# Two graph-attention layers, each followed by a routed mixture of experts

A Trainium2 kernel in raw Bass, and a series of changes to it. Each change is traced through the code, then its result is given.

The kernel works on 64 tiles of 128 x 128 in 16 groups of four, and its rounds run the stages of different groups at once, offset by `LEAD`. The sync and scalar queues load the data, TensorE does the transposes and matmuls into PSUM, and ScalarE, VectorE and Pool share the norms, softmaxes and residuals. For the six experts of the first layer the routing weights are transposed into `wrow`, stored to the scratch `w_dram`, and loaded back broadcast over all partitions into `wide_w`, which `weigh` multiplies into the hidden activations. The third expert bias is added by one matmul of `wrows`, which holds the weights in a high and a low part, against `b3x`, made from `b3`. Counted semaphores order producers and consumers, in the rounds with thresholds that grow with the group number.

## The inputs

The reference program's inputs, by name, type and shape:

~~~text
x: float32 [64, 128, 128]
adj: int32 [64, 128, 128]
L0_gnn_W: float32 [128, 128]
L0_gnn_a: float32 [256]
L0_ffn_router_w1: float32 [128, 64]
L0_ffn_router_b1: float32 [64]
L0_ffn_router_w2: float32 [64, 6]
L0_ffn_router_b2: float32 [6]
L0_ffn_expert_w1: float32 [6, 128, 128]
L0_ffn_expert_b1: float32 [6, 128]
L0_ffn_expert_w2: float32 [6, 128, 128]
L0_ffn_expert_b2: float32 [6, 128]
L0_ffn_expert_w3: float32 [6, 128, 128]
L0_ffn_expert_b3: float32 [6, 128]
L1_gnn_W: float32 [128, 128]
L1_gnn_a: float32 [256, 1]
L1_ffn_Wr: float32 [128, 8]
L1_ffn_br: float32 [8]
L1_ffn_W1: float32 [8, 128, 256]
L1_ffn_b1: float32 [8, 256]
L1_ffn_W2: float32 [8, 256, 128]
L1_ffn_b2: float32 [8, 128]
L1_ffn_gamma: float32 [128]
L1_ffn_beta: float32 [128]
~~~

## The kernel

This version passes the check below. Parts that the changes do not touch are left out, as marked.

~~~python
import concourse.bass as bass
from concourse import mybir
F32 = mybir.dt.float32
F32R = mybir.dt.float32r
BF16 = mybir.dt.bfloat16
I32 = mybir.dt.int32
U32 = mybir.dt.uint32
ALU = mybir.AluOpType
ACT = mybir.ActivationFunctionType
AX = mybir.AxisListType.X
P = 128
NG = 64
GG = 4
N = NG // GG
GW = GG * P
E0 = 6
RH = 64
E1 = 8
FF = 256
FC = FF // P
SLOPE = 0.2
EPS = 1e-5
MASKED = -5.0e9
LIFT = 2.0 ** 120
JUST_BELOW = -1e-30
CAPACITY = float(-(-NG * P * 5 // (4 * E1)))
SLOTS = 6
ROUTE = 14
SLOT = 2 * GG
STRIDE = 172
WIDE = P + 2
KW = GG * E0
KB = 64 + KW
LEAD = {"norm0": 3, "attn0": 2, "route": 1, "experts": 0, "attn1": -1, "pool": -2}
def need(eng, sem, value):
    if not isinstance(value, int) or value > 0:
        eng.wait_ge(sem, value)
def settle(eng, sem, value=1):
    eng.wait_ge(sem, value)
def cols(g):
    return bass.ds(g * GW, GW)
def tiles(ap):
    return ap.rearrange("p (t d) -> p t d", t=GG)
def per_tile(ap):
    return ap.unsqueeze(2).broadcast_to([P, GG, P])
def norm_stage(nc, name):
    st = {}
    st["stats"] = nc.alloc_sbuf_tensor(name + "_stats", [P, GG, 6], F32)
    st["turn"] = nc.alloc_sbuf_tensor(name + "_turn", [P, 1], F32)
    st["mv"] = nc.alloc_sbuf_tensor(name + "_mean_var", [P, GG, 2], F32)
    st["vare"] = nc.alloc_sbuf_tensor(name + "_var_eps", [P, GG], F32)
    st["rstd"] = nc.alloc_sbuf_tensor(name + "_rstd", [P, GG], F32)
    st["stats_ready"] = nc.alloc_semaphore(name + "_stats_ready")
    st["var_ready"] = nc.alloc_semaphore(name + "_var_ready")
    st["vare_ready"] = nc.alloc_semaphore(name + "_vare_ready")
    st["shift"] = nc.alloc_sbuf_tensor(name + "_shift", [P, GG], F32)
    st["shift0"] = nc.alloc_sbuf_tensor(name + "_shift0", [P, GG], F32)
    st["rstd_ready"] = nc.alloc_semaphore(name + "_rstd_ready")
    st["shift_step"] = nc.alloc_semaphore(name + "_shift_step")
    st["xn_ready"] = nc.alloc_semaphore(name + "_xn_ready")
    st["scaled"] = nc.alloc_semaphore(name + "_scaled")
    return st
def norm_measure(st, v, src, g, moments_used):
    for t in range(GG):
# ... lines 65 to 72 left out
def norm_root(st, p, eps, minus_half, g, rstd_used):
    p.wait_ge(st["var_ready"], g + 1)
    p.tensor_tensor(st["vare"][:, :], st["mv"][:, :, 1], eps[:, :], ALU.add).then_inc(st["vare_ready"], 1)
    p.wait_ge(st["vare_ready"], g + 1)
    need(p, rstd_used, g)
    p.tensor_tensor(st["rstd"][:, :], st["vare"][:, :], minus_half[:, :], ALU.pow).then_inc(st["rstd_ready"], 1)
def norm_shift(st, p, minus_one, g):
    p.wait_ge(st["rstd_ready"], g + 1)
    p.tensor_tensor(st["shift0"][:, :], st["mv"][:, :, 0], st["rstd"][:, :], ALU.mult).then_inc(st["shift_step"], 1)
    p.wait_ge(st["shift_step"], 2 * g + 1)
    p.tensor_tensor(st["shift"][:, :], st["shift0"][:, :], minus_one[:, :], ALU.mult)\
        .then_inc(st["shift_step"], 1)
def norm_apply_act(st, a, dst, src, g):
    a.wait_ge(st["shift_step"], 2 * g + 2)
    for t in range(GG):
        last = a.activation(dst(t), src(t), ACT.Identity, bias=st["shift"][:, t:t + 1],
                            scale=st["rstd"][:, t:t + 1])
    last.then_inc(st["xn_ready"], 1)
def norm_apply(st, v, dst, src, g):
    v.wait_ge(st["rstd_ready"], g + 1)
    for t in range(GG):
        last = v.tensor_scalar(dst(t), src(t), st["mv"][:, t, 0:1], st["rstd"][:, t:t + 1],
                               ALU.subtract, ALU.mult)
    last.then_inc(st["xn_ready"], 1)
def norm_apply_pool(st, p, dst, src, const_ready, g):
    settle(p, const_ready)
    p.wait_ge(st["rstd_ready"], g + 1)
    p.tensor_tensor(tiles(dst), tiles(src), per_tile(st["rstd"][:, :]), ALU.mult).then_inc(st["scaled"], 1)
    settle(p, const_ready)
    p.wait_ge(st["scaled"], g + 1)
    p.wait_ge(st["shift_step"], 2 * g + 2)
    p.tensor_tensor(tiles(dst), tiles(dst), per_tile(st["shift"][:, :]), ALU.add).then_inc(st["xn_ready"], 1)
def attn_stage(nc, name, bank, parts):
    st = {}
    def sb(what, cols=GW, dt=F32):
        return nc.alloc_sbuf_tensor(name + "_" + what, [P, cols], dt)
    def sem(what):
        return nc.alloc_semaphore(name + "_" + what)
# ... lines 111 to 119 left out
    st["wh"] = nc.alloc_sbuf_tensor(name + "_wh", [P, GG, P + 4], F32)
    st["src"] = sb("src", P, BF16)
    st["rest"] = nc.alloc_sbuf_tensor(name + "_rest", [P, GG, 2], F32)
# ... lines 123 to 151 left out
def scores_of(st):
    return st["wh"][:, :, P + 1:P + 3]
def part_of(st, q):
    return st["src"][:, :].rearrange("p (w t k) -> p t w k", w=2, t=GG)[:, :, :, q]
def attn_pe_transpose_x(st, pe, ident, src, g, source_ready, value):
    pe.wait_ge(source_ready, value)
    need(pe, st["y_ready"], g)
    for t in range(GG):
        last = pe.transpose(st["bank"][:, t * P:(t + 1) * P], src[:, t * P:(t + 1) * P], ident[:, :])
    last.then_inc(st["xT_done"], 1)
def attn_pe_project(st, pe, g):
    pe.wait_ge(st["xT_ready"], g + 1)
    for t in range(GG):
        last = pe.matmul(st["part"](t)[:, 0:WIDE], st["xT"][:, t * P:(t + 1) * P], st["wc"][:, :],
                         start=True, stop=True, skip_group_check=True)
    last.then_inc(st["wh_done"], 1)
def attn_pe_rows(st, pe, identb, g):
    pe.wait_ge(st["split_step"], 4 * g + 4)
    pe.transpose(st["bank"].bitcast(BF16)[:, 0:P], st["src"][:, :], identb[:, :]).then_inc(st["rows_done"], 1)
# ... lines 171 to 179 left out
def attn_pe_transpose_probs(st, pe, ident, g):
    pe.wait_ge(st["pr_ready"], g + 1)
    for t in range(GG):
        last = pe.transpose(st["bank"][:, t * P:(t + 1) * P], st["pr"][:, t * P:(t + 1) * P], ident[:, :])
    last.then_inc(st["prT_done"], 1)
def attn_pe_aggregate(st, pe, g):
    pe.wait_ge(st["prT_ready"], g + 1)
    for t in range(GG):
        s = slice(t * P, (t + 1) * P)
        last = pe.matmul(st["part"](t)[:, 0:P + 1], st["prT"][:, s], st["wh"][:, t, 0:P + 1],
                         start=True, stop=True, skip_group_check=True)
    last.then_inc(st["agg_done"], 1)
def attn_act_xT(st, a, g):
    a.wait_ge(st["xT_done"], g + 1)
    need(a, st["wh_done"], g)
    a.activation(st["xT"][:, :], st["bank"][:, :], ACT.Copy).then_inc(st["xT_ready"], 1)
def attn_act_rows(st, a, g):
    a.wait_ge(st["rows_done"], g + 1)
    need(a, st["z_done"], g)
    a.activation(st["rows"][:, :], st["bank"].bitcast(BF16)[:, 0:P], ACT.Copy).then_inc(st["rows_ready"], 1)
def attn_act_z(st, a, g):
    a.wait_ge(st["z_done"], g + 1)
    need(a, st["elu_ready"], g)
    a.activation(st["lk"][:, :], st["bank"][:, :], ACT.Copy).then_inc(st["z_ready"], 1)
# ... lines 204 to 211 left out
def attn_act_prT(st, a, g):
    a.wait_ge(st["prT_done"], g + 1)
    need(a, st["x_ready"], g)
    a.activation(st["prT"][:, :], st["bank"][:, :], ACT.Copy).then_inc(st["prT_ready"], 1)
def attn_act_elu(st, a, g):
    a.wait_ge(st["y_ready"], g + 1)
    a.activation(st["lk"][:, :], st["y"][:, :], ACT.Exp).then_inc(st["yexp_ready"], 1)
    a.wait_ge(st["yexp_ready"], g + 1)
    a.activation(st["lk"][:, :], st["lk"][:, :], ACT.Relu, bias=1.0, scale=-1.0).then_inc(st["yneg_ready"], 1)
# ... lines 221 to 228 left out
def attn_dve_max(st, v, g):
    v.wait_ge(st["z_ready"], g + 1)
    v.scalar_tensor_tensor(st["lk"][:, :], st["lk"][:, :], SLOPE, st["lk"][:, :], ALU.mult, ALU.max)\
        .then_inc(st["lk_ready"], 1)
    v.wait_ge(st["lk_ready"], g + 1)
    need(v, st["pr_ready"], g)
    v.tensor_reduce(st["nm"][:, :], tiles(st["lk"][:, :]), AX, ALU.max, negate=True).then_inc(st["nm_ready"], 1)
def attn_dve_y(st, v, g):
    v.wait_ge(st["agg_done"], g + 1)
    v.reciprocal(st["rsum"][:, :], st["parts"][:, :, 0]).then_inc(st["rsum_ready"], 1)
    v.wait_ge(st["rsum_ready"], g + 1)
    v.tensor_tensor(tiles(st["y"][:, :]), st["parts"][:, :, 1:P + 1], per_tile(st["rsum"][:, :]), ALU.mult)\
        .then_inc(st["y_ready"], 1)
def attn_dve_elu(st, v, g):
    v.wait_ge(st["yneg_ready"], g + 1)
    v.scalar_tensor_tensor(st["prT"][:, :], st["lk"][:, :], -1.0, st["y"][:, :], ALU.mult, ALU.max)\
        .then_inc(st["elu_ready"], 1)
def attn_pool_split(st, p, zero, g):
# ... lines 247 to 254 left out
    p.tensor_tensor(part_of(st, 2), st["rest"][:, :, :], part_of(st, 1), ALU.subtract).then_inc(st["split_step"], 1)
def attn_pool_residual(st, p, x, src, const_ready, g):
    settle(p, const_ready)
    p.wait_ge(st["elu_ready"], g + 1)
    p.tensor_tensor(x[:, cols(g)], src, st["prT"][:, :], ALU.add).then_inc(st["x_ready"], 1)
def build(nc, A, out):
    def sb(name, shape, dt=F32):
        return nc.alloc_sbuf_tensor(name, shape, dt)
    def sem(name):
        return nc.alloc_semaphore(name)
    bank = [nc.alloc_psum_tensor("bank%d" % b, [P, GW], F32)[:, :] for b in range(4)]
    wide = nc.alloc_psum_tensor("wide", [P, 4 * GW], F32)
# ... lines 267 to 269 left out
    at1_parts = wide[:, 2 * GW - P - 40:2 * GW - P - 40 + GG * STRIDE]
    const_ready = sem("const_ready")
    x = sb("x", [P, NG * P])
    shift3 = sb("shift3", [P, NG])
# ... lines 274 to 309 left out
    b2 = sb("b2", [P, E0])
    b3 = sb("b3", [KB, P])
    b3h = sb("b3h", [KB, P], F32R)
    b3l = sb("b3l", [KB, P])
    b3x = sb("b3x", [KB, GG, P], F32R)
    wrow = sb("wrow", [KW, P])
    wrows = sb("wrows", [KB, P], F32R)
    wide_w = sb("wide_w", [P, E0, GW])
    h1 = sb("h1", [P, 2, GW])
    h2 = sb("h2", [P, 2, GW])
# ... lines 320 to 334 left out
    qrc = sb("qrc", [P, GG])
    wgt = sb("wgt", [P, E0, GG])
    W2 = sb("W2", [P, E1, FF])
    msum = sb("msum", [P, NG])
# ... lines 339 to 357 left out
    w_dram = nc.dram_tensor("w_scratch", (2, E0, GW), F32).ap()
    br_dram = nc.dram_tensor("br_scratch", (3, (E1 * FC + E1) * P), BF16).ap()
# ... lines 360 to 368 left out
    adj_loaded = sem("adj_loaded")
    small_loaded = sem("small_loaded")
    early_loaded = sem("early_loaded")
    late_loaded = sem("late_loaded")
    const_step = sem("const_step")
    wT_done = sem("wT_done")
    wT_ready = sem("wT_ready")
    wa_done = sem("wa_done")
    wa_ready = sem("wa_ready")
    wc_done = sem("wc_done")
    wc_ready = sem("wc_ready")
    spread_step = sem("spread_step")
    level_ready = sem("level_ready")
    b3_zero = sem("b3_zero")
    ones_ready = sem("ones_ready")
    split_step = sem("split_step")
    mask_ready = sem("mask_ready")
    r_xnT_done = sem("r_xnT_done")
    xnTh_ready = sem("xnTh_ready")
    xnTl_ready = sem("xnTl_ready")
    rh_done = sem("rh_done")
    rh_ready = sem("rh_ready")
    lg_done = sem("lg_done")
    lg_ready = sem("lg_ready")
    route_step = sem("route_step")
    pe0_ready = sem("pe0_ready")
    pq_ready = sem("pq_ready")
    wrow_done = sem("wrow_done")
    wrow_ready = sem("wrow_ready")
    wrow_high = sem("wrow_high")
    wrow_low = sem("wrow_low")
    w_stored = sem("w_stored")
    w_loaded = [sem("w_loaded%d" % e) for e in range(E0)]
    l1_done = sem("l1_done")
    l2_done = sem("l2_done")
    l3_done = sem("l3_done")
    h1_ready = sem("h1_ready")
    h2_ready = sem("h2_ready")
    h2w_ready = sem("h2w_ready")
    x_experts_ready = sem("x_experts_ready")
    p_xnT_done = sem("p_xnT_done")
    xnT3_ready = sem("xnT3_ready")
    res_normed = sem("res_normed")
    head_pe = sem("head_pe")
    head_act = sem("head_act")
    head_dve = sem("head_dve")
    head_diag = sem("head_diag")
    gw_ready = sem("gw_ready")
    gidx_ready = sem("gidx_ready")
    br_step = sem("br_step")
    brow_zero = sem("brow_zero")
    br_stored = sem("br_stored")
    brow_loaded = sem("brow_loaded")
    w1_loaded = [sem("w1_loaded%d" % q) for q in range(SLOT)]
    mixed = sem("mixed")
    up_done = sem("up_done")
    gelu_ready = sem("gelu_ready")
    down_done = sem("down_done")
    xb_ready = sem("xb_ready")
    sum_ready = sem("sum_ready")
    scaled_ready = sem("scaled_ready")
    fin_ready = sem("fin_ready")
    stored = [sem("stored%d" % q) for q in range(2)]
    EARLY = 16 * 6
    SMALL = 16 * 19
    LATE = 16 * 8
# ... lines 435 to 442 left out
    def chosen(engine, first, count):
        return nc.values_load_multi_w_load_instructions(
            gidx[0:1, bass.ds(first * 2, 2 * count)], engines=(engine,), min_val=0, max_val=E1 - 1,
            skip_runtime_bounds_check_because="clamped to these bounds where gidx is written")[1]
    def live(stage, i0, shift=0):
        return 0 <= i0 + LEAD[stage] + shift < N
    def newest(i, i0, stage):
        lead = LEAD[stage] + 1
        if isinstance(i, int):
            return max(0, min(i + lead, N))
        return i + lead
    with nc.Block() as block:
        @block.sync
        def _(sp):
            xg = A["x"].rearrange("(g t) p d -> g p t d", t=GG)
            ag = A["adj"].rearrange("(g t) p d -> g p t d", t=GG)
            def load_late():
                w2d = A["L1_ffn_W2"].rearrange("e (c f) d -> f e c d", c=FC)
                for c in range(FC):
                    sp.dma_start(W2[:, :, c * P:(c + 1) * P], w2d[:, :, c, :]).then_inc(late_loaded, 16)
                sp.dma_start(brsrc[0:E1 * FC, :], A["L1_ffn_b1"].rearrange("e (c p) -> (e c) p", c=FC)).then_inc(late_loaded, 16)
                sp.dma_start(brsrc[E1 * FC:, :], A["L1_ffn_b2"]).then_inc(late_loaded, 16)
                sp.dma_start(wr[:, :], A["L1_ffn_Wr"]).then_inc(late_loaded, 16)
                sp.dma_start(br[:, :], A["L1_ffn_br"].partition_broadcast(NG)).then_inc(late_loaded, 16)
                sp.dma_start(gamma[:, :], A["L1_ffn_gamma"].partition_broadcast(P)).then_inc(late_loaded, 16)
                sp.dma_start(beta[:, :], A["L1_ffn_beta"].partition_broadcast(P)).then_inc(late_loaded, 16)
            def load(g, par):
                settle(sp, const_ready)
                need(sp, x_loaded, 16 * g)
                sp.dma_start(tiles(x[:, cols(g)]), xg[g] if isinstance(g, int) else
                             xg[bass.ds(g, 1)].rearrange("a p t d -> p (a t) d")).then_inc(x_loaded, 16)
                settle(sp, const_ready)
                need(sp, xin_loaded, 16 * g)
                need(sp, at0["xT_done"], g - 1)
                sp.dma_start(tiles(xin[:, par, :]), xg[g] if isinstance(g, int) else
                             xg[bass.ds(g, 1)].rearrange("a p t d -> p (a t) d")).then_inc(xin_loaded, 16)
                settle(sp, const_ready)
                need(sp, adj_loaded, 16 * g)
                need(sp, mask_ready, g - 1)
                sp.dma_start(tiles(adj_in[:, par, :]), ag[g] if isinstance(g, int) else
                             ag[bass.ds(g, 1)].rearrange("a p t d -> p (a t) d")).then_inc(adj_loaded, 16)
            sp.dma_start(at0["w"][:, 0:P], A["L0_gnn_W"]).then_inc(early_loaded, 16)
            sp.dma_start(at1["w"][:, 0:P], A["L1_gnn_W"]).then_inc(early_loaded, 16)
            def weights(g, par):
                settle(sp, const_ready)
                need(sp, h2w_ready, (g - 1) * E0 + 1)
                settle(sp, const_ready)
                sp.wait_ge(wrow_ready, g + 1)
                sp.dma_start(w_dram[par].rearrange("e (t p) -> (e t) p", p=P), wrow[:, :]).then_inc(w_stored, 16)
                settle(sp, const_ready)
                sp.wait_ge(w_stored, 16 * g + 16)
                for e in range(E0):
                    if e > 0:
                        settle(sp, const_ready)
                        need(sp, h2w_ready, (g - 1) * E0 + e + 1)
                    sp.dma_start(wide_w[:, e, :], w_dram[par, e].partition_broadcast(P)).then_inc(w_loaded[e], 16)
            load(0, 0)
            load(1, 1)
            load_late()
            def body(i, i0):
                if i0 >= 2 - LEAD["norm0"] and live("norm0", i0):
                    load(i + 3, (i0 + 1) % 2)
                if live("route", i0):
                    weights(i + 1, (i0 + 1) % 2)
            rounds(sp, body)
            sp.wait_ge(br_step, 4)
            sp.dma_start(br_dram.rearrange("q (a p) -> a q p", p=P), brpart[:, :, :]).then_inc(br_stored, 16)
            sp.wait_ge(br_stored, 16)
            sp.wait_ge(brow_zero, 3)
            cut = E1 * FC * P
            sp.dma_start(b1row[0:3, :, :].rearrange("q e f -> q (e f)"), br_dram[:, 0:cut]).then_inc(brow_loaded, 16)
            sp.dma_start(b2row[0:3, :, :].rearrange("q e f -> q (e f)"), br_dram[:, cut:]).then_inc(brow_loaded, 16)
            def load_w1(g, par):
                picked = chosen(mybir.EngineType.SP, GG * g, GG)
                for t in range(GG):
                    slot = GG * par + t
                    need(sp, up_done, GG * g + t + 1 - SLOT)
                    for k in range(2):
                        sp.dma_start(w1c[:, slot, k, :], A["L1_ffn_W1"][bass.ds(picked[2 * t + k], 1)]
                                     .rearrange("a d f -> d (a f)")).then_inc(w1_loaded[slot], 16)
            sp.wait_ge(gidx_ready, 1)
            for g in range(2):
                load_w1(g, g)
            with sp.Fori(2, N - 1, 2) as g:
                load_w1(g, 0)
                load_w1(g + 1, 1)
        @block.gpsimd
        def _(p):
            p.memset(b3[:, :], 0.0).then_inc(b3_zero, 1)
            p.memset(ident[:, :], 0.0).then_inc(const_step, 1)
            p.memset(identb[:, :], 0.0).then_inc(const_step, 1)
            p.memset(centre[:, :], -1.0 / P).then_inc(const_step, 1)
            p.wait_ge(const_step, 3)
            for m in (ident, identb):
                p.affine_select(out=m[:, :], in_=m[:, :], compare_op=ALU.not_equal, fill=1.0, base=0,
                                pattern=[[-1, P]], channel_multiplier=1).then_inc(const_ready, 1)
            p.affine_select(out=centre[:, :], in_=centre[:, :], compare_op=ALU.not_equal, fill=1.0 - 1.0 / P, base=0,
                            pattern=[[-1, P]], channel_multiplier=1).then_inc(const_ready, 1)
            p.memset(minus_half[:, :], -0.5).then_inc(const_ready, 1)
            p.memset(eps[:, :], EPS).then_inc(const_ready, 1)
            p.memset(minus_one[:, :], -1.0).then_inc(const_ready, 1)
            p.memset(ones[:, :], 1.0).then_inc(const_ready, 1)
            p.memset(zero[:, :, :], 0.0)
            p.memset(at0["wh"][:, :, 0:1], 1.0).then_inc(ones_ready, 1)
            p.memset(at1["wh"][:, :, 0:1], 1.0).then_inc(ones_ready, 1)
            p.memset(at0["src"][:, :], 0.0).then_inc(spread_step, 1)
            p.memset(at1["src"][:, :], 0.0).then_inc(spread_step, 1)
            p.memset(spread[:, :, :, :], 0.0).then_inc(spread_step, 1)
            for q in range(3):
                p.wait_ge(spread_step, 3 + q)
                p.affine_select(out=spread[:, :, :, :].rearrange("p w t d -> p (w t) d"),
                                in_=spread[:, :, :, :].rearrange("p w t d -> p (w t) d"),
                                compare_op=ALU.not_equal, fill=1.0, base=-q,
                                pattern=[[-16, 2 * GG], [0, P]], channel_multiplier=1).then_inc(spread_step, 1)
            def later_constants():
                p.memset(level[:, :, :], JUST_BELOW).then_inc(const_step, 1)
                p.memset(tilemark[:, :, :], 0.0).then_inc(const_step, 1)
                p.memset(wrows[:, :].bitcast(F32), 0.0).then_inc(const_step, 1)
                p.wait_ge(const_step, 6)
                p.affine_select(out=level[:, :, :], in_=level[:, :, :], compare_op=ALU.is_gt, fill=0.0, base=0,
                                pattern=[[1, E0], [-1, E0]], channel_multiplier=0).then_inc(level_ready, 1)
                p.affine_select(out=tilemark[:, :, :], in_=tilemark[:, :, :], compare_op=ALU.not_equal, fill=1.0,
                                base=0, pattern=[[-1, GG], [-GG, P // GG]], channel_multiplier=1)\
                    .then_inc(const_step, 1)
                p.memset(onesb[:, :], 1.0).then_inc(brow_zero, 1)
                p.memset(b1row[:, :, :], 0.0).then_inc(brow_zero, 1)
                p.memset(b2row[:, :, :], 0.0).then_inc(brow_zero, 1)
            def body(i, i0):
                if live("attn0", i0):
                    attn_pool_split(at0, p, zero, i + 2)
                if live("route", i0):
                    norm_root(rn, p, eps, minus_half, i + 1, rn["xn_ready"])
                if live("attn1", i0):
                    norm_root(at1["norm"], p, eps, minus_half, i - 1, at1["wh_ready"])
                if live("attn1", i0, -1):
                    attn_pool_residual(at1, p, x, xe[:, i0 % 2, :], const_ready, i - 2)
                if live("attn1", i0):
                    attn_pool_split(at1, p, zero, i - 1)
                if live("pool", i0):
                    g = i - 2
                    norm_root(pn, p, eps, minus_half, g, pn["xn_ready"])
                    norm_shift(pn, p, minus_one, g)
                    p.tensor_copy(rstd3[:, bass.ds(g * GG, GG)], pn["rstd"][:, :])
                    p.wait_ge(pn["shift_step"], 2 * g + 2)
                    p.tensor_copy(shift3[:, bass.ds(g * GG, GG)], pn["shift"][:, :])
                    settle(p, const_ready)
                    need(p, p_xnT_done, g)
                    norm_apply_pool(pn, p, p_xn[:, :], x[:, cols(g)], const_ready, g)
                if live("norm0", i0):
                    norm_root(at0["norm"], p, eps, minus_half, i + 3, at0["wh_ready"])
                if live("attn0", i0):
                    attn_pool_residual(at0, p, x, x[:, cols(i + 2)], const_ready, i + 2)
                if i0 == -LEAD["attn0"]:
                    later_constants()
            rounds(p, body)
# ... lines 598 to 604 left out
                need(p, fin_ready, g - 1)
                p.tensor_tensor(tiles(xb[par][:, :]), tiles(x[:, cols(g)]),
                                beta[:, :].unsqueeze(1).broadcast_to([P, GG, P]), ALU.add).then_inc(xb_ready, 1)
            def finish(g, par):
                p.wait_ge(fn["xn_ready"], g + 1)
                p.tensor_tensor(tiles(sm[par][:, :]), tiles(sm[par][:, :]),
                                gamma[:, :].unsqueeze(1).broadcast_to([P, GG, P]), ALU.mult)\
                    .then_inc(scaled_ready, 1)
            for g in range(4):
                group(g, g, g % 2)
            with p.Fori(4, N - 1, 2) as g:
                group(g, 4, 0)
                group(g + 1, 5, 1)
            finish(N - 2, 0)
            norm_root(fn, p, eps, minus_half, N - 1, fn["xn_ready"])
            finish(N - 1, 1)
        @block.scalar
        def _(a):
            with nc.allow_non_contiguous_dma(reason="bias columns, once"):
                a.dma_start(at0["a"][:, :], A["L0_gnn_a"].rearrange("(t p) -> p t", p=P)).then_inc(early_loaded, 16)
                a.dma_start(at1["a"][:, :], A["L1_gnn_a"].rearrange("(t p) a -> p (t a)", p=P))\
                    .then_inc(early_loaded, 16)
                a.dma_start(h1[:, :, :].rearrange("p a f -> p (a f)")[:, 0:E0 * P],
                            A["L0_ffn_expert_w1"].rearrange("e d h -> d e h")).then_inc(early_loaded, 16)
                a.dma_start(h2[:, 0, 0:RH], A["L0_ffn_router_w1"]).then_inc(early_loaded, 16)
                a.dma_start(rb1[:, :], A["L0_ffn_router_b1"].unsqueeze(1)).then_inc(small_loaded, 16)
                a.dma_start(rw2[0:RH, :], A["L0_ffn_router_w2"]).then_inc(small_loaded, 16)
                a.dma_start(rw2[RH:RH + 1, :], A["L0_ffn_router_b2"].unsqueeze(0)).then_inc(small_loaded, 16)
                a.dma_start(b1[:, :], A["L0_ffn_expert_b1"].rearrange("e p -> p e")).then_inc(small_loaded, 16)
                a.dma_start(b2[:, :], A["L0_ffn_expert_b2"].rearrange("e p -> p e")).then_inc(small_loaded, 16)
                a.dma_start(w2[:, :, :], A["L0_ffn_expert_w2"].rearrange("e d h -> d e h"))\
                    .then_inc(small_loaded, 16)
                a.dma_start(w3[:, :, :], A["L0_ffn_expert_w3"].rearrange("e d h -> d e h"))\
                    .then_inc(small_loaded, 16)
                a.wait_ge(b3_zero, 1)
                for q in range(3):
                    for t in range(GG):
                        a.dma_start(b3[32 * q + t:32 * q + KW:GG, :], A["L0_ffn_expert_b3"]).then_inc(small_loaded, 16)
            def relu2(n, e):
                a.wait_ge(l2_done, n + 1)
                need(a, h2w_ready, n - 1)
                a.activation(h2[:, e % 2, :], b_h2[:, :], ACT.Relu, bias=b2[:, e:e + 1]).then_inc(h2_ready, 1)
            def relu1(n, e):
                a.wait_ge(l1_done, n + 1)
                a.activation(h1[:, e % 2, :], b_h1[:, :], ACT.Relu, bias=b1[:, e:e + 1]).then_inc(h1_ready, 1)
            def x_tile(g):
                return lambda t: x[:, bass.ds(g * GW + t * P, P)]
            def buf_tile(buf):
                return lambda t: buf[:, t * P:(t + 1) * P]
            def pooled(g):
                a.wait_ge(p_xnT_done, g + 1)
                for t in range(GG):
                    m = bass.ds(g * GG + t, 1)
                    last = a.activation(xnT3[:, bass.ds(g * GW + t * P, P)], b_pool[:, t * P:(t + 1) * P],
                                        ACT.Copy, accum_out=msum[:, m])
                last.then_inc(xnT3_ready, 1)
            def body(i, i0):
                run = live("experts", i0)
                if i0 == -LEAD["route"]:
                    a.wait_ge(small_loaded, SMALL)
                    a.wait_ge(split_step, 4)
                attn0, attn1, route, pool = (live(k, i0) for k in ("attn0", "attn1", "route", "pool"))
# ... lines 667 to 731 left out
                if route:
                    g = i + 1
                    a.wait_ge(wrow_ready, g + 1)
                    a.activation(wrows[0:KW, :], wrow[:, :], ACT.Copy).then_inc(wrow_high, 1)
                    a.activation(wrows[64:KB, :], wrow[:, :], ACT.Copy).then_inc(wrow_high, 1)
            rounds(a, body)
            for at, dst, src in ((3, hd[:, 3, :], hd[:, 1, :]), (12, hd[:, 8, :], hd[:, 7, :]),
# ... lines 739 to 741 left out
            def gelus(m, t):
                a.wait_ge(up_done, m + 1)
                need(a, down_done, m - 3)
                a.activation(hid[t][:, :], up_bank[t][:, :], ACT.Gelu).then_inc(gelu_ready, 1)
            outg = out.rearrange("(g t) p d -> g p t d", t=GG)
            def store(g, par):
                settle(a, const_ready)
                a.wait_ge(fin_ready, g + 1)
                dst = outg[g] if isinstance(g, int) else outg[bass.ds(g, 1)].rearrange("a p t d -> p (a t) d")
                a.dma_start(dst, tiles(fin[par][:, :])).then_inc(stored[par], 16)
            def residual(g, par):
                need(a, sum_ready, g - 1)
                for q in range(GG):
                    m = bass.ds(g * GG + q, 1)
                    last = a.activation(res[par][:, q * P:(q + 1) * P], x_tile(g)(q), ACT.Identity,
                                        bias=shift3[:, m], scale=rstd3[:, m])
                last.then_inc(res_normed, 1)
# ... lines 759 to 778 left out
        def _(v):
# ... lines 780 to 788 left out
            def split_w1():
                v.wait_ge(early_loaded, EARLY)
                raw = h1[:, :, :].rearrange("p a f -> p (a f)")[:, 0:E0 * P]
                v.tensor_copy(w1h[:, :], raw).then_inc(split_step, 1)
                v.tensor_copy(rw1h[:, :], h2[:, 0, 0:RH]).then_inc(split_step, 1)
                v.wait_ge(split_step, 2)
                v.tensor_tensor(w1l[:, :], raw, w1h[:, :].bitcast(F32), ALU.subtract).then_inc(split_step, 1)
                v.tensor_tensor(rw1l[:, :], h2[:, 0, 0:RH], rw1h[:, :].bitcast(F32), ALU.subtract)\
                    .then_inc(split_step, 1)
            def split_b3():
                v.wait_ge(small_loaded, SMALL)
                v.wait_ge(const_step, 7)
                v.wait_ge(level_ready, 1)
                v.tensor_reduce(rowtile[:, :], tilemark[:, :, :], AX, ALU.max).then_inc(split_step, 1)
                v.tensor_copy(b3h[:, :], b3[:, :]).then_inc(split_step, 1)
                v.wait_ge(split_step, 6)
                v.tensor_tensor(b3l[:, :], b3[:, :], b3h[:, :].bitcast(F32), ALU.subtract).then_inc(split_step, 1)
                v.wait_ge(split_step, 7)
                for t in range(GG):
                    v.tensor_scalar(b3x[0:64, t, :], b3h[0:64, :].bitcast(F32), rowtile[0:64, t:t + 1], None, ALU.mult)
                    v.tensor_scalar(b3x[64:KB, t, :], b3l[64:KB, :], rowtile[64:KB, t:t + 1], None, ALU.mult)\
                        .then_inc(split_step, 1)
                v.memset(rh[RH:RH + 1, :], 1.0).then_inc(split_step, 1)
            def x_tile(g):
                return lambda t: x[:, bass.ds(g * GW + t * P, P)]
            def buf_tile(buf):
                return lambda t: buf[:, t * P:(t + 1) * P]
            def make_mask(g, par):
                v.wait_ge(adj_loaded, 16 * g + 16)
                v.tensor_scalar(mask[:, cols(g)], adj_in[:, par, :], 0.0, MASKED, ALU.is_le, ALU.mult)\
                    .then_inc(mask_ready, 1)
            def weigh(n, g, e):
                v.wait_ge(h2_ready, n + 1)
                v.wait_ge(w_loaded[e], 16 * g + 16)
                need(v, l3_done, n - 1)
                v.tensor_tensor(h2w[:, e % 2, :], h2[:, e % 2, :], wide_w[:, e, :], ALU.mult).then_inc(h2w_ready, 1)
            def route_first(g):
                base = ROUTE * g
                v.wait_ge(lg_done, g + 1)
                v.tensor_copy(lg[:, :, :], b_misc[:, 0:GG * E0].rearrange("p (t e) -> p t e", t=GG))\
                    .then_inc(lg_ready, 1)
                v.wait_ge(lg_ready, g + 1)
                v.tensor_reduce(lgmx[:, :], lg[:, :, :], AX, ALU.max).then_inc(route_step, 1)
                v.wait_ge(route_step, base + 1)
                v.tensor_tensor(lgd[:, :, :], lg[:, :, :], lgmx[:, :].unsqueeze(2).broadcast_to([P, GG, E0]),
                                ALU.subtract).then_inc(route_step, 1)
            def route_rank(g):
                base = ROUTE * g
                v.wait_ge(pe0_ready, g + 1)
                v.tensor_reduce(psum_[:, :], pe0[:, :, :], AX, ALU.add).then_inc(route_step, 1)
                v.wait_ge(route_step, base + 3)
                v.reciprocal(prc[:, :], psum_[:, :]).then_inc(route_step, 1)
                v.wait_ge(route_step, base + 4)
                v.tensor_tensor(prob[:, :, :], pe0[:, :, :], prc[:, :].unsqueeze(2).broadcast_to([P, GG, E0]),
                                ALU.mult).then_inc(route_step, 1)
                v.scalar_tensor_tensor(lifted[:, :, :], pe0[:, :, :], LIFT,
                                       prc[:, :].unsqueeze(2).broadcast_to([P, GG, E0]), ALU.mult, ALU.mult)\
                    .then_inc(route_step, 1)
                v.wait_ge(route_step, base + 5)
                v.tensor_tensor(pd[:, :, :], prob[:, :, :], prc[:, :].unsqueeze(2).broadcast_to([P, GG, E0]),
                                ALU.subtract).then_inc(route_step, 1)
                v.wait_ge(route_step, base + 6)
                mine = lifted[:, :, :].unsqueeze(3).broadcast_to([P, GG, E0, E0])
                other = lifted[:, :, :].unsqueeze(2).broadcast_to([P, GG, E0, E0])
# ... lines 853 to 860 left out
            def route_weights(g):
# ... lines 862 to 872 left out
                need(v, wrow_done, g)
                v.tensor_tensor(wgt[:, :, :].rearrange("p e t -> p t e"), pqs[:, :, :],
                                qrc[:, :].unsqueeze(2).broadcast_to([P, GG, E0]), ALU.mult).then_inc(route_step, 1)
            def weight_rows(g):
                v.wait_ge(wrow_done, g + 1)
                need(v, w_stored, 16 * g)
                need(v, wrow_high, 2 * g)
                need(v, wrow_low, g)
                v.tensor_copy(wrow[:, :], b_misc[0:KW, 0:P]).then_inc(wrow_ready, 1)
            def weight_low(g):
                v.wait_ge(wrow_high, 2 * g + 2)
                v.tensor_tensor(wrows[32:32 + KW, :], wrow[:, :], wrows[0:KW, :].bitcast(F32), ALU.subtract)\
                    .then_inc(wrow_low, 1)
            def split_br():
# ... lines 887 to 894 left out
            def measure(st, g, source_ready, value, src=None):
                settle(v, const_ready)
                v.wait_ge(source_ready, value)
                need(v, st["var_ready"], g)
                norm_measure(st, v, src or x_tile(g), g, st["xn_ready"] if st in (rn, pn) else st["rstd_ready"])
# ... lines 900 to 972 left out
            def step(ins):
                count[0] += 1
                ins.then_inc(head_dve, 1)
                v.wait_ge(head_dve, count[0])
            def h(j, w=E1):
                return hd[:, j, 0:w]
            def softmax(src, e, j):
                step(v.tensor_reduce(h(j, 1), src, AX, ALU.max))
                step(v.tensor_scalar(e, src, h(j, 1), None, ALU.subtract))
            def softmax_end(e, dst, j, nth):
                v.wait_ge(head_act, nth)
                step(v.tensor_reduce(h(j, 1), e, AX, ALU.add))
                step(v.reciprocal(h(j, 1), h(j, 1)))
                step(v.tensor_scalar(dst, e, h(j, 1), None, ALU.mult))
# ... lines 987 to 1011 left out
            def tail_sum(g, par):
# ... lines 1013 to 1026 left out
                last.then_inc(sum_ready, 1)
                settle(v, const_ready)
                v.wait_ge(sum_ready, g + 1)
                norm_measure(fn, v, buf_tile(sm[par]), g, fn["xn_ready"])
            def finish(g, par):
                v.wait_ge(scaled_ready, g + 1)
                v.wait_ge(xb_ready, g + 1)
                need(v, stored[par], 8 * (g - par))
                v.tensor_tensor(fin[par][:, :], sm[par][:, :], xb[par][:, :], ALU.add).then_inc(fin_ready, 1)
            def group(g, g0, par):
                if g0 > 0:
                    tail_sum(g - 1, 1 - par)
                if g0 > 1:
                    finish(g - 2, par)
# ... lines 1041 to 1050 left out
        def _(pe):
            pe.wait_ge(early_loaded, EARLY)
            pe.wait_ge(const_ready, 3)
            for at in (at0, at1):
                pe.transpose(at["bank"][:, 0:P], at["w"][:, 0:P], ident[:, :]).then_inc(wT_done, 1)
# ... lines 1056 to 1062 left out
            pe.wait_ge(wc_ready, 2)
            pe.wait_ge(const_ready, 7)
            def layer1(n, g, par, e):
                ws = slice(e * P, (e + 1) * P)
                pe.matmul(b_h1[:, :], w1h[:, ws], xnTh[:, par, :], start=True, stop=False)
                pe.matmul(b_h1[:, :], w1l[:, ws], xnTh[:, par, :], start=False, stop=False)
                pe.matmul(b_h1[:, :], w1h[:, ws], xnTl[:, par, :], start=False, stop=True)\
                    .then_inc(l1_done, 1)
            def layer2(n, e):
                pe.wait_ge(h1_ready, n + 1)
                need(pe, h2_ready, n)
                pe.matmul(b_h2[:, :], w2[:, e, :], h1[:, e % 2, :], start=True, stop=True).then_inc(l2_done, 1)
            def bias3(g):
                pe.wait_ge(wrow_high, 2 * g + 2)
                pe.wait_ge(wrow_low, g + 1)
                need(pe, x_experts_ready, g)
                pe.matmul(b_out[:, :], wrows[:, :], b3x[:, :, :].rearrange("p t d -> p (t d)"), start=True, stop=False,
                          skip_group_check=True)
            def layer3(n, e):
                pe.wait_ge(h2w_ready, n + 1)
                for t in range(GG):
                    s = slice(t * P, (t + 1) * P)
                    last = pe.matmul(b_out[:, s], h2w[:, e % 2, s], w3[:, e, :], start=False,
                                     stop=(e == E0 - 1), skip_group_check=True)
                last.then_inc(l3_done, 1)
            def weights_transpose(g):
                pe.wait_ge(route_step, ROUTE * (g + 1))
                pe.transpose(b_misc[0:KW, 0:P], wgt[:, :, :].rearrange("p e t -> p (e t)"), ident[:, :])\
                    .then_inc(wrow_done, 1)
            def route_transpose(i, i0):
# ... lines 1093 to 1105 left out
            def route_logits(g):
                pe.wait_ge(rh_ready, g + 1)
                for t in range(GG):
                    last = pe.matmul(b_misc[:, t * E0:(t + 1) * E0], rh[:, t * P:(t + 1) * P], rw2[:, :],
                                     start=True, stop=True)
                last.then_inc(lg_done, 1)
# ... lines 1112 to 1119 left out
            def body(i, i0):
# ... lines 1121 to 1127 left out
                if i0 == -LEAD["route"]:
                    pe.wait_ge(small_loaded, SMALL)
                    pe.wait_ge(split_step, 12)
                    pe.wait_ge(const_step, 7)
                if run:
                    layer2(n, 0)
# ... lines 1134 to 1267 left out
_INS = ["x", "adj", "L0_gnn_W", "L0_gnn_a", "L0_ffn_router_w1", "L0_ffn_router_b1", "L0_ffn_router_w2",
        "L0_ffn_router_b2", "L0_ffn_expert_w1", "L0_ffn_expert_b1", "L0_ffn_expert_w2", "L0_ffn_expert_b2",
        "L0_ffn_expert_w3", "L0_ffn_expert_b3", "L1_gnn_W", "L1_gnn_a", "L1_ffn_Wr", "L1_ffn_br",
        "L1_ffn_W1", "L1_ffn_b1", "L1_ffn_W2", "L1_ffn_b2", "L1_ffn_gamma", "L1_ffn_beta"]
def kernel(**inputs):
# ... lines 1273 to 1277 left out
    for name in _INS:
        a = _np.ascontiguousarray(inputs[name])
        arrays["in_" + name] = a
        args[name] = nc.dram_tensor("in_" + name, a.shape, mybir.dt.from_np(a.dtype), kind="ExternalInput").ap()
    out = nc.dram_tensor("out_0", (NG, P, P), F32, kind="ExternalOutput").ap()
# ... lines 1283 to 1286 left out
~~~

## The check

Each version is built for the chip and then run in the instruction-level simulator with its race detector on. The run must end, and the outputs must be finite and agree with the reference within bounds. A version can fail by a data race (a PSUM bank conflict among them), a semaphore race, a deadlock, NaN or inf, wrong values, a read of memory that it has not written, or a refusal by the build. The simulator fills memory that was never written with NaN and refuses most reads of bytes that still belong to an earlier tile.

## Change 1, to the kernel above

~~~diff
--- before.py
+++ after.py
@@ -31,6 +31,7 @@
 WIDE = P + 2
 KW = GG * E0
 KB = 64 + KW
+EL = 3
 LEAD = {"norm0": 3, "attn0": 2, "route": 1, "experts": 0, "attn1": -1, "pool": -2}
 def need(eng, sem, value):
     if not isinstance(value, int) or value > 0:
@@ -398,7 +399,7 @@
     wrow_high = sem("wrow_high")
     wrow_low = sem("wrow_low")
     w_stored = sem("w_stored")
-    w_loaded = [sem("w_loaded%d" % e) for e in range(E0)]
+    w_loaded = [sem("w_loaded%d" % e) for e in range(E0 // EL)]
     l1_done = sem("l1_done")
     l2_done = sem("l2_done")
     l3_done = sem("l3_done")
@@ -485,17 +486,18 @@
             sp.dma_start(at1["w"][:, 0:P], A["L1_gnn_W"]).then_inc(early_loaded, 16)
             def weights(g, par):
                 settle(sp, const_ready)
-                need(sp, h2w_ready, (g - 1) * E0 + 1)
+                need(sp, h2w_ready, (g - 1) * E0 + EL)
                 settle(sp, const_ready)
                 sp.wait_ge(wrow_ready, g + 1)
                 sp.dma_start(w_dram[par].rearrange("e (t p) -> (e t) p", p=P), wrow[:, :]).then_inc(w_stored, 16)
                 settle(sp, const_ready)
                 sp.wait_ge(w_stored, 16 * g + 16)
-                for e in range(E0):
+                for e in range(0, E0, EL):
                     if e > 0:
                         settle(sp, const_ready)
-                        need(sp, h2w_ready, (g - 1) * E0 + e + 1)
-                    sp.dma_start(wide_w[:, e, :], w_dram[par, e].partition_broadcast(P)).then_inc(w_loaded[e], 16)
+                        need(sp, h2w_ready, (g - 1) * E0 + e + EL)
+                    sp.dma_start(wide_w[:, e:e + EL, :], w_dram[par, e:e + EL].partition_broadcast(P))\
+                        .then_inc(w_loaded[e // EL], 16)
             load(0, 0)
             load(1, 1)
             load_late()
@@ -819,7 +821,7 @@
                     .then_inc(mask_ready, 1)
             def weigh(n, g, e):
                 v.wait_ge(h2_ready, n + 1)
-                v.wait_ge(w_loaded[e], 16 * g + 16)
+                v.wait_ge(w_loaded[e // EL], 16 * g + 16)
                 need(v, l3_done, n - 1)
                 v.tensor_tensor(h2w[:, e % 2, :], h2[:, e % 2, :], wide_w[:, e, :], ALU.mult).then_inc(h2w_ready, 1)
             def route_first(g):
~~~

The change loads `wide_w` with two broadcast DMAs of three experts each instead of six single ones, with one `w_loaded` semaphore per DMA. Two things are to be checked: whether the `h2w_ready` wait ahead of each DMA covers the last reader of all three slices it overwrites, and whether `w_loaded[e // EL]` in `weigh` counts the very DMA that fills `wide_w[:, e, :]`.

Each `weigh` reads one slice of `wide_w` and adds one to `h2w_ready`, six per group in the order of `e`. Slice e of group g - 1 has been read once the count is (g - 1) * 6 + e + 1. The first DMA overwrites slices 0 to 2, whose last reader brings (g - 1) * 6 + 3, and its wait is `(g - 1) * E0 + EL`. The second overwrites slices 3 to 5, and at e = 3 its wait is for (g - 1) * 6 + 6. Both waits cover all three readers. The later threshold ahead of the store closes no circle, because `weight_rows` for group g needs `w_stored` only at 16 * g, the store of group g - 1.

`E0 // EL` gives two semaphores, each raised by 16 per group. `e // EL` is 0 for slices 0 to 2 and 1 for slices 3 to 5, the same split as `e:e + EL`. Group g + 1's DMA on a semaphore follows a `weigh` that awaited 16 * g + 16 there, so increments of two groups never mix and the count names the right DMA.

Verdict: it passes the check.

Result: the version passed the check.

## Change 2, to the kernel above

~~~diff
--- before.py
+++ after.py
@@ -484,17 +484,13 @@
             sp.dma_start(at0["w"][:, 0:P], A["L0_gnn_W"]).then_inc(early_loaded, 16)
             sp.dma_start(at1["w"][:, 0:P], A["L1_gnn_W"]).then_inc(early_loaded, 16)
             def weights(g, par):
-                settle(sp, const_ready)
-                need(sp, h2w_ready, (g - 1) * E0 + 1)
-                settle(sp, const_ready)
                 sp.wait_ge(wrow_ready, g + 1)
+                for e in range(E0):
+                    need(sp, w_loaded[e], 16 * g)
                 sp.dma_start(w_dram[par].rearrange("e (t p) -> (e t) p", p=P), wrow[:, :]).then_inc(w_stored, 16)
-                settle(sp, const_ready)
                 sp.wait_ge(w_stored, 16 * g + 16)
                 for e in range(E0):
-                    if e > 0:
-                        settle(sp, const_ready)
-                        need(sp, h2w_ready, (g - 1) * E0 + e + 1)
+                    need(sp, h2w_ready, (g - 1) * E0 + e + 1)
                     sp.dma_start(wide_w[:, e, :], w_dram[par, e].partition_broadcast(P)).then_inc(w_loaded[e], 16)
             load(0, 0)
             load(1, 1)
~~~

The change drops the `settle` calls from `weights`, puts waits on every `w_loaded[e]` before the store to `w_dram`, and moves the first `h2w_ready` wait after it. Two things are to be checked: whether `w_loaded[e]` at `16 * g` means that all earlier reads of `w_dram[par]` have ended, and whether each load into `wide_w[:, e, :]` still follows the previous group's `weigh` of that slice.

The calls alternate `par`, so the store of group g overwrites the half of `w_dram` that the six loads of group g - 2 read. Each load adds 16 to its own `w_loaded[e]` once per group, and 16 * g is the sum for groups 0 to g - 1. A load whose data has landed has finished reading its source. The six waits stand directly ahead of the store, and the loads they await were issued by earlier calls on the same queue, so the half is free and no wait depends on something behind it.

In the loop `need(sp, h2w_ready, (g - 1) * E0 + e + 1)` now precedes each load, e = 0 included. `weigh` adds one per slice, so that value is the count after group g - 1 has read slice e. For g = 0 the six values run from -5 to 0, `need` emits nothing, and no earlier reader exists. The dropped `settle` calls awaited `const_ready` at 1, which Pool's constants raise and which orders neither `w_dram` nor `wide_w`.

Verdict: it passes the check.

Result: the version passed the check.

## Change 3, on top of change 2

~~~diff
--- before.py
+++ after.py
@@ -484,12 +484,15 @@
             sp.dma_start(at0["w"][:, 0:P], A["L0_gnn_W"]).then_inc(early_loaded, 16)
             sp.dma_start(at1["w"][:, 0:P], A["L1_gnn_W"]).then_inc(early_loaded, 16)
             def weights(g, par):
+                settle(sp, const_ready)
+                need(sp, h2w_ready, (g - 1) * E0)
+                settle(sp, const_ready)
                 sp.wait_ge(wrow_ready, g + 1)
-                for e in range(E0):
-                    need(sp, w_loaded[e], 16 * g)
                 sp.dma_start(w_dram[par].rearrange("e (t p) -> (e t) p", p=P), wrow[:, :]).then_inc(w_stored, 16)
+                settle(sp, const_ready)
                 sp.wait_ge(w_stored, 16 * g + 16)
                 for e in range(E0):
+                    settle(sp, const_ready)
                     need(sp, h2w_ready, (g - 1) * E0 + e + 1)
                     sp.dma_start(wide_w[:, e, :], w_dram[par, e].partition_broadcast(P)).then_inc(w_loaded[e], 16)
             load(0, 0)
@@ -628,6 +631,9 @@
                 a.dma_start(rw2[RH:RH + 1, :], A["L0_ffn_router_b2"].unsqueeze(0)).then_inc(small_loaded, 16)
                 a.dma_start(b1[:, :], A["L0_ffn_expert_b1"].rearrange("e p -> p e")).then_inc(small_loaded, 16)
                 a.dma_start(b2[:, :], A["L0_ffn_expert_b2"].rearrange("e p -> p e")).then_inc(small_loaded, 16)
+                for q in range(3):
+                    for t in range(GG):
+                        a.dma_start(b3[32 * q + t:32 * q + KW:GG, :], A["L0_ffn_expert_b3"]).then_inc(small_loaded, 16)
                 a.dma_start(w2[:, :, :], A["L0_ffn_expert_w2"].rearrange("e d h -> d e h"))\
                     .then_inc(small_loaded, 16)
                 a.dma_start(w3[:, :, :], A["L0_ffn_expert_w3"].rearrange("e d h -> d e h"))\
~~~

The change replaces the `w_loaded` waits in `weights` by `settle` calls and an `h2w_ready` wait, and adds twelve `b3` loads before the scalar queue's `b3_zero` wait. Two things are to be checked: whether every DMA into `b3` is ordered after the memset that signals `b3_zero`, and whether `small_loaded` at `SMALL` means that every load counted on it has landed.

Pool's block opens with `p.memset(b3[:, :], 0.0).then_inc(b3_zero, 1)`, over all 88 rows. The scalar queue opens with nine loads that wait for nothing, from `at0["a"]` to `b2`, and the twelve added loads of `b3` follow directly. `a.wait_ge(b3_zero, 1)` stands after `w2` and `w3`, ahead of the old twelve only. The page "Trainium Architecture — The Big Picture" of the Trainium skill says that engines run in parallel and synchronize only through semaphores. The first added load, into rows 0, 4, ..., 20, and the memset thus write the same rows with no order between them, and the memset can land second and zero them.

`small_loaded` now receives 7 + 12 + 12 = 31 loads, or 496, against `SMALL` = 16 * 19 = 304. The 19 loads issued ahead of the `b3_zero` wait make 304 alone, so `split_b3` can go on before any of the last twelve has landed. This second fault lies with later readers; the unordered write happens among the queue's opening loads.

Verdict: it fails with a data race.

Result: the version failed with a data race.

~~~text
RaceCondition: Single-core race (core 0)
WRITE(b3) without proper synchronization with prior op WRITE(b3) which is Pool instruction #5, but this WRITE is only synchronized with Pool instructions through #4. The current op is SDMA packets on HWDGE queue of Activation (qActDynamicHW) engines 0,1,2,3,4,5 (#9 on engine 0).
Prior Instruction I-696 :  PL Memset out=[dt.float32@b3_set:[[128, 88], [1, 128]]] mode=Const constant=0  update:S[b3_zero]++1
Current Instruction I-1433 : ACT DMACopy out=[dt.float32@b3_set:[[512, 6], [1, 128]]] in=[dt.float32@in_L0_ffn_expert_b3_set:[[128, 6], [1, 128]]] queue=qActDynamicHW mode=Copy oob_is_err=True cce_op=AluOpType.bypass single_packet=False ant_dge_precooked=False  update:S[small_loaded]+=16
~~~
